# Edge-placement ranks taken from the SBUF copy, with the ordering moved between engines, and a retimed vector pipeline in the per-unit message sums of the last layer

A Trainium2 kernel in raw Bass, reviewed for correctness before it was run.

## The reference

~~~python
import numpy as np
import jax
import jax.numpy as jnp
def _softmax(x, axis=-1):
    return jax.nn.softmax(x, axis=axis)
def _gelu(x):
    return jax.nn.gelu(x, approximate=True)
def _silu(x):
    return jax.nn.silu(x)
def _sigmoid(x):
    return jax.nn.sigmoid(x)
def _layernorm(x, axis=-1, eps=1e-05):
    m = jnp.mean(x, axis=axis, keepdims=True)
    v = jnp.var(x, axis=axis, keepdims=True)
    return (x - m) / jnp.sqrt(v + eps)
def _scatter_add(tgt, idx, src, axis=0):
    return tgt.at[idx].add(src)
def _segment_sum(src, seg, n):
    return jax.ops.segment_sum(src, seg, n)
kernel_name = 'mk_gnn_resnorm_d2_gnn_r8_c9614d'
def setup_inputs(seed: int=0):
    np.random.seed(seed)
    _w = jnp.asarray
    def _rec_inputs():
        import jax
        import jax.numpy as jnp
        _gk = jax.random.key(seed)
        x = -0.000202 + 1 * jax.random.normal(jax.random.fold_in(_gk, 1), (12500, 64), jnp.float32)
        src = jax.random.randint(jax.random.fold_in(_gk, 2), (200000,), 0, 12500, jnp.int32)
        dst = jax.random.randint(jax.random.fold_in(_gk, 3), (200000,), 0, 12500, jnp.int32)
        _o = jnp.argsort(dst, stable=True)
        src = src[_o]
        dst = dst[_o]
        edge_attr_32 = 0.000155561 + 1.00019 * jax.random.normal(jax.random.fold_in(_gk, 12), (200000, 32), jnp.float32)
        edge_weight = jax.random.uniform(jax.random.fold_in(_gk, 14), (200000,), jnp.float32, 0.0, 0.999999)
        edge_weight_n2 = jax.random.uniform(jax.random.fold_in(_gk, 15), (200000,), jnp.float32, 0.0, 0.999999)
        return (x, src, dst, edge_attr_32, edge_weight, edge_weight_n2)
    x, src, dst, edge_attr_32, edge_weight, edge_weight_n2 = _rec_inputs()
    def _L0_gnn_setup():
        import jax, jax.numpy as jnp
        import numpy as np
        N = 12500
        E = 150000
        F = 64
        D = 32
        G = 64
        EPS = 1e-05
        NEG_SLOPE = 0.01
        def _cgconv(x, src, dst, attr, Wf, bf, Ws, bs):
            z = jnp.concatenate([x[dst], x[src], attr], axis=-1)
            m = jax.nn.sigmoid(z @ Wf + bf) * jax.nn.softplus(z @ Ws + bs)
            agg = jax.ops.segment_sum(m, dst, num_segments=N)
            return agg + x
        def _graph_norm(x, batch, w, b, ms):
            cnt = jax.ops.segment_sum(jnp.ones((N,), x.dtype), batch, num_segments=G)
            cnt = jnp.maximum(cnt, 1.0)[:, None]
            mean = jax.ops.segment_sum(x, batch, num_segments=G) / cnt
            out = x - mean[batch] * ms
            var = jax.ops.segment_sum(out * out, batch, num_segments=G) / cnt
            std = jnp.sqrt(var + EPS)
            return w * out / std[batch] + b
        def _leaky_relu(x):
            return jnp.where(x >= 0, x, NEG_SLOPE * x)
        key = jax.random.key(seed)
        ks = jax.random.split(key, 16)
        Z = 2 * F + D
        s = 1.0 / np.sqrt(Z)
        inp = {'x': jax.random.normal(ks[0], (N, F), dtype=jnp.float32), 'index': jax.random.randint(ks[1], (2, E), 0, N, dtype=jnp.int64), 'attr': jax.random.normal(ks[2], (E, D), dtype=jnp.float32), 'batch': jnp.sort(jax.random.randint(ks[3], (N,), 0, G, dtype=jnp.int64)), 'Wf1': jax.random.uniform(ks[4], (Z, F), jnp.float32, -s, s), 'bf1': jax.random.uniform(ks[5], (F,), jnp.float32, -s, s), 'Ws1': jax.random.uniform(ks[6], (Z, F), jnp.float32, -s, s), 'bs1': jax.random.uniform(ks[7], (F,), jnp.float32, -s, s), 'gw1': jnp.ones((F,), jnp.float32), 'gb1': jnp.zeros((F,), jnp.float32), 'gm1': jnp.ones((F,), jnp.float32), 'Wf2': jax.random.uniform(ks[8], (Z, F), jnp.float32, -s, s), 'bf2': jax.random.uniform(ks[9], (F,), jnp.float32, -s, s), 'Ws2': jax.random.uniform(ks[10], (Z, F), jnp.float32, -s, s), 'bs2': jax.random.uniform(ks[11], (F,), jnp.float32, -s, s), 'gw2': jnp.ones((F,), jnp.float32), 'gb2': jnp.zeros((F,), jnp.float32), 'gm2': jnp.ones((F,), jnp.float32)}
        return inp
    _L0_gnn_all = _L0_gnn_setup()
    _L0_gnn_in = {k: v for k, v in _L0_gnn_all.items() if k in ('Wf1', 'bf1', 'Ws1', 'bs1', 'gw1', 'gb1', 'gm1', 'Wf2', 'bf2', 'Ws2', 'bs2', 'gw2', 'gb2', 'gm2')}
    del _L0_gnn_all
    def _L1_gnn_setup():
        import jax, jax.numpy as jnp
        import numpy as np
        N, E, D_IN, D_OUT = (8192, 131072, 64, 64)
        EPS = 1e-08
        key = jax.random.key(seed)
        ks = jax.random.split(key, 8)
        h = jax.random.normal(ks[0], (N, D_IN), dtype=jnp.float32)
        edge_index = jax.random.randint(ks[1], (2, E), 0, N, dtype=jnp.int64 if jax.config.jax_enable_x64 else jnp.int32)
        adj_v = jax.random.uniform(ks[2], (E,), dtype=jnp.float32)
        deg_v = jax.random.uniform(ks[3], (E,), dtype=jnp.float32)
        W = jax.random.normal(ks[4], (D_IN, D_OUT), dtype=jnp.float32) / np.sqrt(D_IN)
        b = jax.random.normal(ks[5], (D_OUT,), dtype=jnp.float32) * 0.01
        deg_coeff = jnp.array([0.5, 0.0], dtype=jnp.float32)
        coeff_param = jnp.zeros((3,), dtype=jnp.float32)
        scale_param = 2.0 * jnp.ones((1,), dtype=jnp.float32)
        return {'h': h, 'edge_index': edge_index, 'adj_v': adj_v, 'deg_v': deg_v, 'W': W, 'b': b, 'deg_coeff': deg_coeff, 'coeff_param': coeff_param, 'scale_param': scale_param}
    _L1_gnn_all = _L1_gnn_setup()
    _L1_gnn_in = {k: v for k, v in _L1_gnn_all.items() if k in ('W', 'b', 'deg_coeff', 'coeff_param', 'scale_param')}
    del _L1_gnn_all
    return {'x': x, 'src': src, 'dst': dst, 'edge_attr_32': edge_attr_32, 'edge_weight': edge_weight, 'edge_weight_n2': edge_weight_n2, 'L0_gnn_Wf1': _L0_gnn_in['Wf1'], 'L0_gnn_bf1': _L0_gnn_in['bf1'], 'L0_gnn_Ws1': _L0_gnn_in['Ws1'], 'L0_gnn_bs1': _L0_gnn_in['bs1'], 'L0_gnn_gw1': _L0_gnn_in['gw1'], 'L0_gnn_gb1': _L0_gnn_in['gb1'], 'L0_gnn_gm1': _L0_gnn_in['gm1'], 'L0_gnn_Wf2': _L0_gnn_in['Wf2'], 'L0_gnn_bf2': _L0_gnn_in['bf2'], 'L0_gnn_Ws2': _L0_gnn_in['Ws2'], 'L0_gnn_bs2': _L0_gnn_in['bs2'], 'L0_gnn_gw2': _L0_gnn_in['gw2'], 'L0_gnn_gb2': _L0_gnn_in['gb2'], 'L0_gnn_gm2': _L0_gnn_in['gm2'], 'L1_gnn_W': _L1_gnn_in['W'], 'L1_gnn_b': _L1_gnn_in['b'], 'L1_gnn_deg_coeff': _L1_gnn_in['deg_coeff'], 'L1_gnn_coeff_param': _L1_gnn_in['coeff_param'], 'L1_gnn_scale_param': _L1_gnn_in['scale_param']}
def reference(x, src, dst, edge_attr_32, edge_weight, edge_weight_n2, L0_gnn_Wf1, L0_gnn_bf1, L0_gnn_Ws1, L0_gnn_bs1, L0_gnn_gw1, L0_gnn_gb1, L0_gnn_gm1, L0_gnn_Wf2, L0_gnn_bf2, L0_gnn_Ws2, L0_gnn_bs2, L0_gnn_gw2, L0_gnn_gb2, L0_gnn_gm2, L1_gnn_W, L1_gnn_b, L1_gnn_deg_coeff, L1_gnn_coeff_param, L1_gnn_scale_param):
    import jax
    import jax.numpy as jnp
    def _L0_gnn_ref(x, index, attr, batch, Wf1, bf1, Ws1, bs1, gw1, gb1, gm1, Wf2, bf2, Ws2, bs2, gw2, gb2, gm2):
        import jax, jax.numpy as jnp
        import numpy as np
        N = 12500
        E = 150000
        F = 64
        D = 32
        G = 64
        EPS = 1e-05
        NEG_SLOPE = 0.01
        def _cgconv(x, src, dst, attr, Wf, bf, Ws, bs):
            z = jnp.concatenate([x[dst], x[src], attr], axis=-1)
            m = jax.nn.sigmoid(z @ Wf + bf) * jax.nn.softplus(z @ Ws + bs)
            agg = jax.ops.segment_sum(m, dst, num_segments=N)
            return agg + x
        def _graph_norm(x, batch, w, b, ms):
            cnt = jax.ops.segment_sum(jnp.ones((N,), x.dtype), batch, num_segments=G)
            cnt = jnp.maximum(cnt, 1.0)[:, None]
            mean = jax.ops.segment_sum(x, batch, num_segments=G) / cnt
            out = x - mean[batch] * ms
            var = jax.ops.segment_sum(out * out, batch, num_segments=G) / cnt
            std = jnp.sqrt(var + EPS)
            return w * out / std[batch] + b
        def _leaky_relu(x):
            return jnp.where(x >= 0, x, NEG_SLOPE * x)
        src, dst = (index[0], index[1])
        h = _leaky_relu(_graph_norm(_cgconv(x, src, dst, attr, Wf1, bf1, Ws1, bs1), batch, gw1, gb1, gm1))
        h = _leaky_relu(_graph_norm(_cgconv(h, src, dst, attr, Wf2, bf2, Ws2, bs2), batch, gw2, gb2, gm2))
        return h
    def _L1_gnn_ref(h, edge_index, adj_v, deg_v, W, b, deg_coeff, coeff_param, scale_param):
        import jax, jax.numpy as jnp
        import numpy as np
        N, E, D_IN, D_OUT = (8192, 131072, 64, 64)
        EPS = 1e-08
        n_nodes = h.shape[0]
        Wh = h @ W + b
        row, col = (edge_index[0], edge_index[1])
        sc = jax.nn.softplus(deg_coeff[0] * deg_v + deg_coeff[1])
        Wr = Wh[row]
        Wc = Wh[col]
        dot = jnp.sum(Wr * Wc, axis=-1)
        nr = jnp.sqrt(jnp.sum(Wr * Wr, axis=-1))
        nc = jnp.sqrt(jnp.sum(Wc * Wc, axis=-1))
        sim = dot / jnp.maximum(nr * nc, EPS)
        sim_pos = jax.nn.relu(sim)
        sim_neg = -jax.nn.relu(-sim)
        no_diag = (row != col).astype(Wh.dtype)
        base = adj_v * sc * no_diag
        prop_pos = jax.ops.segment_sum((base * sim_pos)[:, None] * Wc, row, num_segments=n_nodes)
        prop_neg = jax.ops.segment_sum((base * sim_neg)[:, None] * Wc, row, num_segments=n_nodes)
        coeff = jax.nn.softmax(coeff_param)
        scale = jax.nn.softplus(scale_param)
        return scale * (coeff[0] * prop_pos + coeff[1] * prop_neg + coeff[2] * Wh)
    edge_index = jnp.stack([src, dst])
    batch0 = jnp.zeros((12500,), jnp.int32)
    x = _layernorm(x + _L0_gnn_ref(x, edge_index, edge_attr_32, batch0, L0_gnn_Wf1, L0_gnn_bf1, L0_gnn_Ws1, L0_gnn_bs1, L0_gnn_gw1, L0_gnn_gb1, L0_gnn_gm1, L0_gnn_Wf2, L0_gnn_bf2, L0_gnn_Ws2, L0_gnn_bs2, L0_gnn_gw2, L0_gnn_gb2, L0_gnn_gm2), axis=-1)
    x = _layernorm(x + _L1_gnn_ref(x, edge_index, edge_weight, edge_weight_n2, L1_gnn_W, L1_gnn_b, L1_gnn_deg_coeff, L1_gnn_coeff_param, L1_gnn_scale_param), axis=-1)
    return x
_drawn_inputs = setup_inputs
def setup_inputs(seed=0):
    import zlib
    import numpy as np
    out = dict(_drawn_inputs(seed))
    spreads = {'L0_gnn_gw1': (1.0, 0.2),
     'L0_gnn_gb1': (0.0, 0.337),
     'L0_gnn_gm1': (1.0, 0.2),
     'L0_gnn_gw2': (1.0, 0.2),
     'L0_gnn_gb2': (0.0, 0.1),
     'L0_gnn_gm2': (1.0, 0.2),
     'L1_gnn_coeff_param': (0.0, 0.279)}
    factors = {'edge_weight_n2': 3.626,
     'L0_gnn_bf1': 8.0,
     'L0_gnn_bs1': 8.0,
     'L0_gnn_bf2': 8.0,
     'L0_gnn_bs2': 8.0,
     'L1_gnn_b': 6.838}
    for name, (base, spread) in spreads.items():
        noise = np.random.default_rng([zlib.crc32(name.encode()), seed]).standard_normal(out[name].shape)
        drawn = base * np.exp(spread * noise) if base else spread * noise
        out[name] = jnp.asarray(drawn.astype(out[name].dtype))
    for name, factor in factors.items():
        out[name] = (out[name] * factor).astype(out[name].dtype)
    return out
~~~

## The kernel before

This version passed the check below.

Parts that the change does not touch are left out, as marked.

~~~python
from contextlib import ExitStack
import numpy as np
import concourse.bass as bass
from concourse import mybir
P = 128
N, E, D, DA = 12500, 200000, 64, 32
TILES = 4
COLS = TILES * P
NT = -(-N // P)
NP = NT * P
GROUPS = 2 * (-(-E // (4 * COLS)))
PAIRS = GROUPS // 2
NB = 4
TRIPS = GROUPS // NB
HALF = GROUPS * COLS
EP = 2 * HALF
SLOTS = 2 * TILES
CH = 7
CHUNKS = NT // CH
CP = CHUNKS // 2
CW = CH * D
SEARCH = 448
AHEAD = 1
PADS_FROM = (N - (P - 1) * NT) * D
PAD_HALF = (NT * D - PADS_FROM) // 2
CLASSES = 4
CB = CLASSES * NT
RW = D + 3
WEIGHT_AT, NORM_AT, ROW_AT = D, D + 1, D + 2
PARTS = 4
PART = 2 * P
UNIT = PARTS * PART
NU = 8
UNITS = -(-(EP // PART + NT) // (PARTS * NU)) * NU
IDS = UNITS * PARTS // P
UTRIPS = UNITS // NU
BROWS = UNITS * UNIT
ZB = 32 * RW
ZW = ZB
BCLEARS = BROWS // P * RW // ZB
MAGIC = 1.5 * 2.0 ** 23
ZI = 28 * D
CLEARS = EP // P * D // ZI
GATE_MIN = -44.0
EPS = 1e-5
SIM_EPS = 1e-8
SLOPE = 0.01
assert GROUPS % NB == 0 and NT % (2 * CH) == 0 and SEARCH * SEARCH == EP and N > (P - 1) * NT
assert IDS * P == UNITS * PARTS and IDS <= 2 * TILES
assert BCLEARS * ZB * P == BROWS * RW and BCLEARS >= TRIPS and PAD_HALF <= ZW >= ZI and NU == 2 * NB
ALU = mybir.AluOpType
ACT = mybir.ActivationFunctionType
AX = mybir.AxisListType
# ... lines 54 to 57 left out
class Steps:
    def __init__(self, engine, sem):
        self.engine, self.sem, self.total, self.k, self.at = engine, sem, 0, 0, 0
    def begin(self, trip=0, per=0):
        self.at, self.k = self.total + trip * per, 0
    def end(self, trips=1, per=None):
        assert per is None or per == self.k, (per, self.k)
        self.total += trips * self.k
        self.at, self.k = self.total, 0
    def then(self, instruction):
# ... lines 68 to 70 left out
def gnn(nc, x, dst_rows, dst_blocks, dst_prev, block_last, seam_dst, src_g, dst_e, adj_e, deg_e,
        attr_t, conv, W, b, deg_coeff, coeff_param, scale_param, out):
    with ExitStack() as ctx:
        def sb(name, shape, dt=F32):
            return ctx.enter_context(nc.sbuf_tensor(name, shape, dt))
        def psum(name, shape):
            return ctx.enter_context(nc.psum_tensor(name, shape, F32))
        def sem(name):
            return ctx.enter_context(nc.semaphore(name))
# ... lines 80 to 83 left out
        def dram(name, shape, dt=F32):
            return nc.dram_tensor(name, shape, dt).ap()
# ... lines 86 to 127 left out
        H = sb("H", [P, NT * D])
        X = sb("X", [P, NT * D])
# ... lines 130 to 145 left out
        G = sb("G", [P, NB, SLOTS * D])
# ... lines 147 to 176 left out
        x2_t = tile(2, CH * P)[0:D + 1]
        hot = tile(2, SLOTS * NT // 2).rearrange("p b c -> p (b c)").bitcast(BF16).rearrange("p (b c) -> p b c", b=2)
        prefix = tile(5, NT)
        base = tile(CLASSES, NT)
# ... lines 181 to 183 left out
        put = tile(NB, SLOTS, RW)
        ranks = tile(2, CB)
        reached = tile(2, CB)
        sq = tile(SLOTS * D)
        pos = tile(SLOTS)
# ... lines 189 to 200 left out
        ps_inj, ps_g = ps_two[:, 0], ps_two[:, 1]
        ps_pos = psum("ps_pos", [P, COLS])
        ps_gv = psum("ps_gv", [P, 2, 2, COLS])
        ps_out = psum("ps_out", [P, COLS])
        s_nodes = sem("x_loaded")
        s_search = sem("search_inputs_loaded")
# ... lines 207 to 284 left out
        s_below = two("ranks_ready")
        s_ranked = two("ranks_used")
        s_reached = two("ranks_copied")
        s_pidx = sem("put_idx_ready")
# ... lines 289 to 291 left out
        s_added = each("group_scattered")
        s_unit = [sem(f"unit_loaded_{i}") for i in range(NU)]
        s_onehot = sem("row_onehot_ready")
        s_att = sem("row_onehot_turned")
# ... lines 296 to 303 left out
        by_two = [s_bidx, s_pnodes, s_stage, s_gnodes, s_hcopy, s_lnv, s_lnr, s_z, s_zt, s_ztc, s_wh, s_whc,
                  s_result, s_injt, s_scan, s_gt, s_xs, s_gates, s_fold, s_soft, s_lns, s_msg,
                  s_sumt, s_turned, s_sums, s_wt, s_hot, s_counted, *s_below, *s_ranked, *s_reached, s_pidx, s_sq, s_norm,
                  s_put, s_onehot, s_att, s_atc, s_wr, s_n2, s_nn, s_dotted, s_wm, s_outs, s_hadd]
        by_sp = [s_ahead_st, s_table, s_out_st, s_stored]
# ... lines 309 to 314 left out
        def put_done(engine, rnd, h, buf):
            if rnd or not at_start(h):
                engine.wait_ge(s_scat[buf], scattered(rnd, h) - 16 * CH)
        def tabled(rnd, h, back=0):
# ... lines 319 to 328 left out
        def udone(h, buf, back=0):
            return h * NU + (buf + 1 + NB - back)
        def put_free(engine, h, buf):
            if not at_start(h):
                engine.wait_ge(s_added[buf], h * (16 * SLOTS))
        def at_start(h):
            return isinstance(h, int) and h == 0
        def all_trips(engine, body, trips):
            body(0)
            with engine.Fori(1, trips) as i:
                body(i)
        def chunk(h, buf):
# ... lines 341 to 352 left out
        def turned(ap, j):
            return ap.rearrange("p (q j) -> p q j", j=TILES)[:, :, j]
        def pipeline(engine, *stages, steps=None, per=0, n=NB, trips=TRIPS, peel=0):
            def step(i, buf):
                for stage_, lag in stages:
                    h = i + (buf - lag) // n
                    if not isinstance(h, int) or 0 <= h < trips:
                        stage_(h, (buf - lag) % n)
            lags = [lag for _, lag in stages]
            head, tail = max(1, -(-max(lags) // n)) + peel, trips + min(0, *lags) // n
            if steps:
                steps.begin()
# ... lines 365 to 368 left out
            with engine.Fori(head, tail) as i:
                if steps:
                    steps.begin(i - head, per)
                for buf in range(n):
                    step(i, buf)
            if steps:
                steps.end(tail - head, per)
                steps.begin()
            for k in range(n * tail, n * trips + max(lags)):
                step(k // n, k % n)
            if steps:
# ... lines 380 to 382 left out
        def _(sp):
# ... lines 384 to 420 left out
            for layer in range(3):
# ... lines 422 to 450 left out
                if layer == 2:
                    pipeline(sp, (load_rows, -2), (load_flags, -1))
                    break
                load_ahead(0, 1)
                load_attr(0, 0)
                pipeline(sp, (load_rows, -2), (load_ahead, -2), (load_attr, -1), (load_flags, -1), (store_sums, 4))
                for buf in range(2):
                    sp.wait_ge(s_stored[buf], stored(layer, TRIPS - 1, 2))
# ... lines 459 to 470 left out
            def load_unit(h, buf):
                if not at_start(h):
                    sp.wait_ge(s_wm, udone(h, buf, NU))
                load(rows[buf], bucket_units[ds(h * NU + buf, 1)].rearrange("u p q c -> p (u q) c"), s_unit[buf])
            pipeline(sp, (load_unit, 0), n=NU, trips=UTRIPS)
            with sp.Fori(0, CP) as i:
                for buf in range(2):
# ... lines 478 to 482 left out
        def _(pool):
# ... lines 484 to 516 left out
            def put_column(layer, h, buf, c):
                if c == 0:
                    wait(s_pnodes, cdone(layer, h, buf))
                    wait(s_stage, cdone(layer, h, buf))
                if layer == 0 and buf == 0 and c == 0 and at_start(h):
                    gather_ahead(CP // 2, CP)
                    for half in range(2):
# ... lines 524 to 527 left out
            for layer in range(3):
                stages = []
                for c in range(CH):
                    if layer == 0:
                        stages.append((lambda h, buf, c=c: find_column(h, buf, c), 0))
                    stages.append((lambda h, buf, c=c: put_column(layer, h, buf, c), 0 if layer else 3))
                pipeline(pool, *stages, n=2, trips=CP)
                table_in = (x, h_d, wh_d)[layer]
                if layer:
# ... lines 537 to 576 left out
        def _(pe):
# ... lines 578 to 585 left out
            for layer in range(2):
# ... lines 587 to 607 left out
                def turn_sums(h, buf):
                    pe.wait_ge(s_sumt, done(layer, h, buf))
                    pe.wait_ge(s_sums, done(layer, h, buf, 1))
                    for j in range(TILES):
                        mm = pe.transpose(ps_out[:, j * P:(j + 1) * P], turned(sum_t[:, buf % 2], j), ident[:])
                    mm.then_inc(s_turned, 1)
                def count(h, buf):
                    pe.wait_ge(s_hot, done(0, h, buf))
                    for k in range(2):
                        mm = pe.matmul(ps_pos[:, 0:CB], ones_b[:], hot[:, buf % 2, k * CB:(k + 1) * CB],
                                       start=at_start(h) and buf + k == 0,
                                       stop=isinstance(h, int) and (h, buf, k) == (TRIPS - 1, NB - 1, 1))
                    mm.then_inc(s_counted, 1)
                pipeline(pe, (turn_rows, 0), (products, 1), (turn_sums, 3), *([(count, 2)] if layer == 0 else []))
                pe.wait_ge(s_part, 2 * layer + 1)
                pe.matmul(ps_out[:, 0:CW], ones[:], total[:], start=True, stop=True).then_inc(s_tot, 1)
                pe.wait_ge(s_part, 2 * layer + 2)
                pe.matmul(ps_out[:, 0:D], ones[:], stat[:, 2], start=True, stop=True).then_inc(s_tot, 1)
            with pe.Fori(0, CP) as i:
                for buf in range(2):
                    pe.wait_ge(s_z, cdone(0, i, buf))
                    pe.wait_ge(s_ztc, cdone(0, i, buf, 1))
                    pe.sem_inc(s_petick, 1)
                    for c in range(CH):
                        mm = pe.transpose(ps_gv[0:D, 0, c // TILES, c % TILES * P:(c % TILES + 1) * P],
                                          z[:, buf, c * D:(c + 1) * D], ident[:])
                    mm.then_inc(s_zt, 1)
                    pe.wait_ge(s_ztc, cdone(0, i, buf))
                    pe.wait_ge(s_whc, cdone(0, i, buf, 1))
                    for c in range(CH):
                        mm = pe.matmul(ps_out[:, c * D:(c + 1) * D], x2_t[:, buf, c * P:(c + 1) * P], w_lin[:],
                                       start=True, stop=True)
                    mm.then_inc(s_wh, 1)
            pe.wait_ge(s_prefix, 1)
            pe.wait_ge(s_stage, cdone(2, CP - 1, 1))
            pe.wait_ge(s_whc, cdone(0, CP - 1, 1))
            for c in range(IDS):
                to = (ps_out, ps_pos)[c // TILES]
                mm = pe.transpose(to[:, c % TILES * P:(c % TILES + 1) * P], part_bucket[:, c:c + 1].to_broadcast([P, P]),
                                  ident[:])
            mm.then_inc(s_bxs, 1)
            ps_rank = (ps_pos, ps_out)
            flat_base = base.rearrange("p c t -> p (c t)")
            def place(h, buf):
                def rank(k):
                    if k or buf or not at_start(h):
                        if k:
                            pe.wait_ge(s_reached[0], done(0, h, buf))
                        else:
                            pe.wait_ge(s_reached[1], done(0, h, buf, 1))
                        if buf or not at_start(h):
                            pe.wait_ge(s_ranked[k], done(0, h, buf, 1))
                        pe.matmul(ps_rank[k][:, 0:CB], last_row, reached[:, 1 - k], start=True, stop=False)
                    else:
                        pe.wait_ge(s_parts, 2)
                        pe.matmul(ps_rank[k][:, 0:CB], last_row, flat_base, start=True, stop=False)
                    return pe.matmul(ps_rank[k][:, 0:CB], upto[:], hot[:, buf % 2, k * CB:(k + 1) * CB],
                                     start=False, stop=True)
                turn_inj(2, h, buf)
                pe.wait_ge(s_hot, done(1, h, buf))
                rank(0).then_inc(s_below[0], 1)
                pe.wait_ge(s_scan, done(2, h, buf))
                pe.wait_ge(s_sq, done(0, h, buf, 1))
                for j in range(TILES):
                    mm = pe.transpose(ps_g[:, j * P:(j + 1) * P], turned(xd_t[:, buf % 2], j), ident[:])
                mm.then_inc(s_wt, 1)
                rank(1).then_inc(s_below[1], 1)
            pipeline(pe, (place, 0))
            turned_ps = ps_gv.rearrange("p b k (t e) -> p b (k t) e", e=P)
            summed = [t[:, 0:PARTS * D].rearrange("p (q f) -> p q f", q=PARTS) for t in (ps_pos, ps_out)]
            def turn_marks(h, buf):
                pe.wait_ge(s_onehot, udone(h, buf))
                pe.wait_ge(s_atc, udone(h, buf, 2))
                for k in range(SLOTS):
                    mm = pe.transpose(turned_ps[:, buf % 2, k], onehot[:, buf % NB, k], ident[:])
                mm.then_inc(s_att, 1)
            buckets = []
            wh_flat = wh_rows.rearrange("p t f -> p (t f)")
            def pick(h, buf):
                if buf % 2 == 0:
                    pe.wait_ge(s_parts, 1)
                    buckets[:] = nc.values_load_multi_w_load_instructions(
                        bucket_at[0:1, 0, ds(h * (PARTS * NU) + PARTS * buf, 2 * PARTS)], engines=(mybir.EngineType.PE,),
                        min_val=0, max_val=(NT - 1) * (D + 1),
                        skip_runtime_bounds_check_because="a count of bucket ends, at most NT - 1")[1]
                    pe.wait_ge(s_whn, 1)
                pe.wait_ge(s_atc, udone(h, buf))
                pe.wait_ge(s_dotted, udone(h, buf, 1))
                for k in range(SLOTS):
                    col = k % TILES * (D + 1)
                    mm = pe.matmul(ps_two[:, k // TILES, col:col + D + 1], onehot_t[:, buf % 2, k],
                                   wh_flat[:, ds(buckets[PARTS * (buf % 2) + k // 2], D + 1)], start=True, stop=True)
                mm.then_inc(s_wr, 1)
            def sum_unit(h, buf):
                pe.wait_ge(s_wm, udone(h, buf))
                pe.wait_ge(s_hadd, udone(h, buf, 2))
                for k in range(SLOTS):
# ... lines 705 to 707 left out
            for buf in range(2):
                turn_marks(0, buf)
            pipeline(pe, (pick, 0), (sum_unit, 1), (turn_marks, -2), n=NU, trips=UTRIPS)
        @block.scalar
        def _(act):
# ... lines 713 to 715 left out
            def clear_rows(i):
                for buf in range(2):
                    if not at_start(i):
                        act.wait_ge(s_cleared[buf], i * 16)
                    act.dma_start(inj_rows[:, ds(i * (2 * ZI) + buf * ZI, ZI)],
# ... lines 721 to 736 left out
            for layer in range(2):
# ... lines 738 to 750 left out
                def copy_sums(h, buf):
                    act.wait_ge(s_turned, done(layer, h, buf))
                    act.wait_ge(s_stored[buf % 2], stored(layer, h, buf, 1))
                    nc.scalar.copy(sums[:, buf % 2], ps_out[:]).then_inc(s_sums, 1)
                def clear_part(k):
                    act.dma_start(bucket_parts[:, ds(k * ZB, ZB)], zeros[:, 0:ZB]).then_inc(s_bclr, 16)
                def clear_bucket(h, buf):
                    if buf == 0:
                        clear_part(h)
                nc.scalar.preload_act_table_set("natural_log_exp_and_others")
                pipeline(act, (copy_rows, 0), (copy_sums, 3), (gates, 1), *([(clear_bucket, 0)] if layer == 0 else []),
                         steps=steps, per=3 * NB)
                if layer == 0:
                    for k in range(TRIPS, BCLEARS):
                        clear_part(k)
                for half in range(2):
                    act.wait_ge(s_centred, 2 * layer + half + 1)
                    nc.scalar.activation(squares[:, halves[half]], H[:, halves[half]],
                                         ACT.Square).then_inc(s_squared, 1)
                act.wait_ge(s_var, layer + 1)
                nc.scalar.activation(stat[:, 4], stat[:, 4], ACT.Sqrt).then_inc(s_std, 1)
                if layer == 0:
                    with act.Fori(0, CP) as i:
                        for buf in range(2):
                            wait(s_stage, cdone(1, i, buf))
                            nc.scalar.copy(H[:, chunk(i, buf)], stage[:, buf]).then_inc(s_hcopy, 1)
                    continue
                with act.Fori(0, CP) as i:
                    for buf in range(2):
                        act.wait_ge(s_lnv, cdone(0, i, buf))
                        nc.scalar.activation(small[:, buf, 2], small[:, buf, 2], ACT.Sqrt).then_inc(s_lnr, 1)
                        wait(s_z, cdone(0, i, buf))
                        nc.scalar.copy(H[:, chunk(i, buf)], z[:, buf]).then_inc(s_hcopy, 1)
                        act.wait_ge(s_zt, cdone(0, i, buf))
                        act.wait_ge(s_wh, cdone(0, i, buf, 2))
                        for k, n in ((0, TILES * P), (1, (CH - TILES) * P)):
                            c = nc.scalar.copy(x2_t[0:D, buf, k * COLS:k * COLS + n], ps_gv[0:D, 0, k, 0:n])
                        c.then_inc(s_ztc, 1)
                        act.wait_ge(s_wh, cdone(0, i, buf))
                        put_done(act, 2, i, buf)
                        act.wait_ge(s_table[buf], tabled(1, i, 1))
                        nc.scalar.copy(stage[:, buf], ps_out[:, 0:CW]).then_inc(s_stage, 1)
                        nc.scalar.copy(wh_rows[:, ccols(i, buf), 0:D], by_node(ps_out[:, 0:CW])).then_inc(s_whc, 1)
            def copy_ranks(h, buf):
                for k, ranks_now in enumerate((ps_pos, ps_out)):
                    act.wait_ge(s_below[k], done(0, h, buf))
                    nc.scalar.copy(reached[:, k], ranks_now[:, 0:CB]).then_inc(s_reached[k], 1)
                    if k == 0:
                        fill_put(h, buf)
            def fill_put(h, buf):
                act.wait_ge(s_wt, done(0, h, buf))
                put_free(act, h, buf)
                cols = ds(h * (NB * SLOTS) + buf * SLOTS, SLOTS)
                nc.scalar.copy(put[:, buf, :, 0:D], by_node(ps_g))
                act.wait_ge(s_norm, done(0, h, buf, 1))
                nc.scalar.activation(sq, ps_g, ACT.Square).then_inc(s_sq, 1)
                nc.scalar.copy(put[:, buf, :, WEIGHT_AT], weight[:, cols])
                nc.scalar.copy(put[:, buf, :, ROW_AT], row_of[:, cols]).then_inc(s_put, 1)
            pipeline(act, (copy_ranks, 0))
            act.wait_ge(s_base, 1)
            nc.scalar.activation(by_node(X[:]), wh_rows[:, :, 0:D], ACT.Square).then_inc(s_whsq, 1)
            def make_marks(h, buf):
                act.wait_ge(s_unit[buf], h * 16 + 16)
                act.wait_ge(s_outs, udone(h, buf, NB))
                row_now = rows[buf].rearrange("p q (j f) -> p (q j) f", f=RW)[:, :, ROW_AT]
                for k in range(SLOTS):
                    away = nc.scalar.activation(onehot[:, buf % NB, k], lane[:], ACT.Abs, bias=row_now[:, k:k + 1])
                steps.then(away)
                both = onehot[:, buf % NB].rearrange("p k e -> p (k e)")
                nc.scalar.activation(both, both, ACT.Relu, bias=1.0, scale=-1.0).then_inc(s_onehot, 1)
            def copy_marks(h, buf):
                act.wait_ge(s_att, udone(h, buf))
                act.wait_ge(s_wr, udone(h, buf, 2))
                nc.scalar.copy(onehot_t[:, buf % 2].rearrange("p k e -> p (k e)"),
                               ps_gv[:, buf % 2].rearrange("p k c -> p (k c)")).then_inc(s_atc, 1)
            def roots(h, buf):
                act.wait_ge(s_n2, udone(h, buf))
                nc.scalar.activation(dots[:, 1], dots[:, 1], ACT.Sqrt).then_inc(s_nn, 1)
            steps.begin()
            for buf in range(3):
                make_marks(0, buf)
            steps.end()
            copy_marks(0, 0)
            pipeline(act, (copy_marks, -1), (roots, 0), (make_marks, -3), steps=steps, per=NU, n=NU, trips=UTRIPS)
            with act.Fori(0, CP) as i:
                for buf in range(2):
                    act.wait_ge(s_lnv, cdone(1, i, buf))
                    nc.scalar.activation(small[:, buf, 2], small[:, buf, 2], ACT.Sqrt).then_inc(s_lnr, 1)
        @block.vector
        def _(dve):
            v = nc.vector
            steps = Steps(dve, s_dve)
# ... lines 843 to 909 left out
            dve.wait_ge(s_nodes, 32)
            pipeline(dve, (find_block, 0), (find_edge, 1), (stage_x, 2), steps=steps, per=2 * (CH + 2 + CH + 1 + 7),
                     n=2, trips=CP, peel=1)
            steps.begin()
            f, e = first[:, 0:NT], first[:, 1:NT + 1]
# ... lines 915 to 971 left out
            def mark_buckets(rnd, h, buf):
# ... lines 973 to 976 left out
                for k in range(SLOTS):
                    mark = v.tensor_scalar(hot[:, buf % 2, k * NT:(k + 1) * NT], lane[:, 0:NT], ids[:, k:k + 1], None,
                                           ALU.is_equal)
                mark.then_inc(s_hot, 1)
            def start_buckets():
                dve.wait_ge(s_counted, done(0, TRIPS - 1, NB - 1))
                counts = ps_pos[:, 0:CB].rearrange("p (c t) -> p c t", t=NT)
                total_, parts_, ends, starts, junk_ = (prefix[:, k] for k in range(5))
                then(v.tensor_reduce(total_, counts.rearrange("p c t -> p t c"), AX.X, ALU.add))
# ... lines 986 to 1001 left out
            for layer in range(2):
# ... lines 1003 to 1022 left out
                def mark(h, buf):
                    mark_buckets(0, h, buf)
                pipeline(dve, (carry, 0), (messages, 2), (fold, 1), *([(mark, 1)] if layer == 0 else []))
                def stage_get(h, buf):
                    v.tensor_scalar(get_nodes[:, buf], last_idx[:, ccols(h, buf)], 0.0, None,
# ... lines 1028 to 1054 left out
                dve.wait_ge(s_tot, 2 * layer + 1)
                then(v.tensor_reduce(stat[:, 0], ps_out[:, 0:CW].rearrange("p (c f) -> p f c", f=D), AX.X, ALU.add))
                then(v.scalar_tensor_tensor(stat[:, 1], stat[:, 0], -1.0 / N, norm_w[:, layer, 2], ALU.mult, ALU.mult))
                for half in range(2):
# ... lines 1059 to 1063 left out
                                         ALU.add))
                dve.wait_ge(s_centred, 2 * layer + 2)
                v.tensor_tensor(stat[:, 2], stat[:, 2], stat[:, 7], ALU.add).then_inc(s_part, 1)
                dve.wait_ge(s_tot, 2 * layer + 2)
                then(v.tensor_tensor(stat[:, 3], stat[:, 1], stat[:, 1], ALU.mult))
                then(v.scalar_tensor_tensor(stat[:, 3], stat[:, 3], float(N - NP), ps_out[:, 0:D], ALU.mult, ALU.add))
                v.tensor_scalar(stat[:, 4], stat[:, 3], 1.0 / N, EPS, ALU.mult, ALU.add).then_inc(s_var, 1)
                dve.wait_ge(s_std, layer + 1)
                then(v.reciprocal(stat[:, 5], stat[:, 4]))
                then(v.tensor_tensor(stat[:, 6], stat[:, 5], norm_w[:, layer, 0], ALU.mult))
                steps.end()
                with dve.Fori(0, CP) as i:
                    steps.begin(i, 4 if layer == 0 else 20)
                    for buf in range(2):
                        hc = H[:, chunk(i, buf)]
                        stage_idx(layer + 1, i, buf)
                        then(v.tensor_tensor(by_node(tmp[:]), by_node(hc), across(stat[:, 6], CH), ALU.mult))
                        then(v.tensor_tensor(by_node(tmp[:]), by_node(tmp[:]), across(norm_w[:, layer, 1], CH), ALU.add))
                        if layer == 0:
                            dve.wait_ge(s_table[buf], tabled(0, i, 1))
                            dve.wait_ge(s_hcopy, cdone(0, i, buf, 2))
                            v.scalar_tensor_tensor(stage[:, buf], tmp[:], SLOPE, tmp[:], ALU.mult,
                                                   ALU.max).then_inc(s_stage, 1)
                            dve.wait_ge(s_stage, cdone(1, i, buf))
                            continue
                        dve.wait_ge(s_zt, cdone(0, i, buf, 2))
                        dve.wait_ge(s_hcopy, cdone(1, i, buf, 2))
                        then(v.scalar_tensor_tensor(z[:, buf], tmp[:], SLOPE, tmp[:], ALU.mult, ALU.max))
                        then(v.tensor_tensor(z[:, buf], z[:, buf], X[:, chunk(i, buf)], ALU.add))
                        layer_norm(z[:, buf], 0, i, buf).then_inc(s_z, 1)
                steps.end(CP, 4 if layer == 0 else 20)
            dve.wait_ge(s_bxs, 1)
            for k, width in enumerate((D + 1, D)):
                for c, table in enumerate((ps_out, ps_pos)):
                    n = min(COLS, IDS * P - c * COLS)
                    turn = v.tensor_scalar(bucket_at[0:1, k, c * COLS:c * COLS + n], table[0:1, 0:n], float(width), None,
                                           ALU.mult)
                turn.then_inc(s_parts, 1)
            def place_group(i):
                for buf in range(NB):
                    mark_buckets(1, i, buf)
                    carry_dst(2, i, buf)
                    for k in range(2):
                        dve.wait_ge(s_reached[k], done(0, i, buf))
                        dve.wait_ge(s_hot, done(1, i, buf))
                        v.tensor_tensor(ranks[:, k], (ps_pos, ps_out)[k][:, 0:CB], hot[:, buf % 2, k * CB:(k + 1) * CB],
                                        ALU.mult).then_inc(s_ranked[k], 1)
                        dve.wait_ge(s_ranked[k], done(0, i, buf))
                        then(v.tensor_reduce(pos[:, k * CLASSES:(k + 1) * CLASSES],
                                             ranks[:, k].rearrange("p (c t) -> p c t", t=NT), AX.X, ALU.add))
                    put_free(dve, i, buf)
                    v.tensor_scalar(put_idx[:, buf], pos, 0.0, None, ALU.add).then_inc(s_pidx, 1)
                    dve.wait_ge(s_sq, done(0, i, buf))
                    v.tensor_reduce(put[:, buf, :, NORM_AT], by_node(sq), AX.X, ALU.add).then_inc(s_norm, 1)
            steps.begin()
            place_group(0)
            steps.end()
            with dve.Fori(1, TRIPS) as i:
                steps.begin(i - 1, 2 * NB)
                place_group(i)
            steps.end(TRIPS - 1, 2 * NB)
            dve.wait_ge(s_whc, cdone(0, CP - 1, 1))
            v.scalar_tensor_tensor(by_node(H[:]), wh_rows[:, :, 0:D], coef[:, 10:11], by_node(H[:]), ALU.mult,
                                   ALU.add).then_inc(s_base, 1)
            dve.wait_ge(s_base, 1)
            dve.wait_ge(s_whsq, 1)
            v.tensor_reduce(wh_rows[:, :, D], by_node(X[:]), AX.X, ALU.add).then_inc(s_whn, 1)
            def weigh(h, buf):
                flat = rows[buf].rearrange("p q (j f) -> p (q j) f", f=RW)
                now = flat.rearrange("p (a j) f -> p a j f", a=2)
                picked = ps_two[:, :, 0:TILES * (D + 1)].rearrange("p a (j f) -> p a j f", f=D + 1)
                def two_halves(t):
                    return t.rearrange("p (a j) -> p a j", a=2)
                dve.wait_ge(s_wr, udone(h, buf))
                dve.wait_ge(s_unit[buf], h * 16 + 16)
                then(v.tensor_tensor(two_halves(dots[:, 0]), picked[:, :, :, D], now[:, :, :, NORM_AT], ALU.mult))
                v.tensor_scalar(dots[:, 1], dots[:, 0], SIM_EPS * SIM_EPS, None, ALU.max).then_inc(s_n2, 1)
                v.tensor_tensor(prod.rearrange("p (a j) f -> p a j f", a=2), picked[:, :, :, 0:D], now[:, :, :, 0:D],
                                ALU.mult).then_inc(s_dotted, 1)
                dve.wait_ge(s_dotted, udone(h, buf))
                then(v.tensor_reduce(dots[:, 2], prod, AX.X, ALU.add))
                dve.wait_ge(s_nn, udone(h, buf))
                then(v.reciprocal(dots[:, 3], dots[:, 1]))
                then(v.tensor_tensor(dots[:, 2], dots[:, 2], dots[:, 3], ALU.mult))
                then(v.tensor_scalar(dots[:, 4], dots[:, 2], 0.0, coef[:, 11:12], ALU.max, ALU.mult))
                then(v.scalar_tensor_tensor(dots[:, 5], dots[:, 2], coef[:, 9:10], dots[:, 4], ALU.mult, ALU.add))
                then(v.tensor_tensor(dots[:, 6], dots[:, 5], flat[:, :, WEIGHT_AT], ALU.mult))
                dve.wait_ge(s_outs, udone(h, buf, 2))
                v.tensor_tensor(w_msg[:, buf % 2], flat[:, :, 0:D], along(dots[:, 6], D), ALU.mult).then_inc(s_wm, 1)
            summed = [t[:, 0:PARTS * D].rearrange("p (q f) -> p q f", q=PARTS) for t in (ps_pos, ps_out)]
            homes = []
            def add_unit(h, buf):
                if buf % 2 == 0:
                    dve.wait_ge(s_parts, 2)
                    homes[:] = nc.values_load_multi_w_load_instructions(
                        bucket_at[0:1, 1, ds(h * (PARTS * NU) + PARTS * buf, 2 * PARTS)], engines=(mybir.EngineType.DVE,), min_val=0,
                        max_val=(NT - 1) * D,
                        skip_runtime_bounds_check_because="a count of bucket ends, at most NT - 1")[1]
                dve.wait_ge(s_outs, udone(h, buf))
                for q in range(PARTS):
                    home = H[:, ds(homes[PARTS * (buf % 2) + q], D)]
                    add = v.tensor_tensor(home, home, summed[buf % 2][:, q], ALU.add)
                    if q < PARTS - 1:
                        then(add)
                add.then_inc(s_hadd, 1)
                dve.wait_ge(s_hadd, udone(h, buf))
            pipeline(dve, (weigh, 0), (add_unit, 2), steps=steps, per=10 * NU, n=NU, trips=UTRIPS)
            with dve.Fori(0, CP) as i:
                steps.begin(i, 14 - 2)
                for buf in range(2):
                    layer_norm(H[:, chunk(i, buf)], 1, i, buf).then_inc(s_result, 1)
                steps.end(CP, 12)
_OUT = (N, D)
def kernel(**inputs):
    import concourse.bacc as bacc
    from concourse.bass_utils import run_bass_kernel_spmd
    a = {k: np.asarray(w) for k, w in inputs.items()}
    def edges(w, fill):
        padded = np.full((EP,) + w.shape[1:], fill, w.dtype)
        padded[:E] = w
        return padded
    def by_slot(w):
        return np.ascontiguousarray(w.reshape(2, GROUPS, P, TILES).transpose(2, 1, 3, 0).reshape(P, -1))
    x = np.zeros((NP, D), a["x"].dtype)
    x[:N] = a["x"]
    src, dst = edges(a["src"], 0), edges(a["dst"], N)
    dst_prev = np.concatenate([np.full(1, -1, dst.dtype), dst[:-1]])
    dst_prev[HALF] = -1
    attr = edges(a["edge_attr_32"], 0).reshape(2, GROUPS, COLS, DA).transpose(1, 0, 3, 2)
    arrays = {
        "x": x, "dst_rows": dst.reshape(P, EP // P), "dst_blocks": dst.reshape(SEARCH, SEARCH),
        "dst_prev": dst_prev.reshape(P, EP // P), "block_last": dst.reshape(SEARCH, SEARCH)[:, -1].reshape(1, SEARCH),
        "seam_dst": dst[HALF:HALF + 1].reshape(1, 1), "src_g": by_slot(src),
        "dst_e": by_slot(dst),
        "adj_e": by_slot(edges(a["edge_weight"], 0)), "deg_e": by_slot(edges(a["edge_weight_n2"], 0)),
        "attr_t": attr.reshape(GROUPS, 2 * DA, COLS),
    }
    for layer in (1, 2):
        for name in ("Wf", "bf", "Ws", "bs", "gw", "gb", "gm"):
            w = a[f"L0_gnn_{name}{layer}"]
            arrays[f"{name}{layer}"] = w if w.ndim == 2 else w.reshape(1, -1)
    arrays["W"] = a["L1_gnn_W"]
    for name in ("b", "deg_coeff", "coeff_param", "scale_param"):
        arrays[name] = a[f"L1_gnn_{name}"].reshape(1, -1)
    arrays = {k: np.ascontiguousarray(w) for k, w in arrays.items()}
    nc = bacc.Bacc("TRN2", target_bir_lowering=False, num_devices=1)
    ap = {k: nc.dram_tensor(f"in_{k}", w.shape, mybir.dt.from_np(w.dtype), kind="ExternalInput").ap()
          for k, w in arrays.items()}
    out = nc.dram_tensor("out", [NP, D], F32, kind="ExternalOutput").ap()
    conv = [[ap[f"{name}{layer}"] for name in ("Wf", "bf", "Ws", "bs", "gw", "gb", "gm")] for layer in (1, 2)]
    gnn(nc, ap["x"], ap["dst_rows"], ap["dst_blocks"], ap["dst_prev"], ap["block_last"], ap["seam_dst"],
        ap["src_g"], ap["dst_e"], ap["adj_e"], ap["deg_e"], ap["attr_t"], conv, ap["W"], ap["b"],
# ... lines 1216 to 1219 left out
~~~

## The change

In the placement phase, VectorE multiplies the bucket one-hots by the ranks that ScalarE has already copied into `reached`, so VectorE no longer reads `ps_pos` and `ps_out` there. TensorE then need not wait for `s_ranked` before it refills `ps_pos` and `ps_out`, and ScalarE takes that wait before it overwrites `reached`. In the unit phase, `add_unit` follows `weigh` by one unit where it followed by two, so sums reach `H` and free their PSUM bank sooner.

~~~diff
--- before.py
+++ after.py
@@ -654,10 +654,8 @@
                         if k:
                             pe.wait_ge(s_reached[0], done(0, h, buf))
                         else:
                             pe.wait_ge(s_reached[1], done(0, h, buf, 1))
-                        if buf or not at_start(h):
-                            pe.wait_ge(s_ranked[k], done(0, h, buf, 1))
                         pe.matmul(ps_rank[k][:, 0:CB], last_row, reached[:, 1 - k], start=True, stop=False)
                     else:
                         pe.wait_ge(s_parts, 2)
                         pe.matmul(ps_rank[k][:, 0:CB], last_row, flat_base, start=True, stop=False)
@@ -793,8 +791,9 @@
                         nc.scalar.copy(wh_rows[:, ccols(i, buf), 0:D], by_node(ps_out[:, 0:CW])).then_inc(s_whc, 1)
             def copy_ranks(h, buf):
                 for k, ranks_now in enumerate((ps_pos, ps_out)):
                     act.wait_ge(s_below[k], done(0, h, buf))
+                    act.wait_ge(s_ranked[k], done(0, h, buf, 1))
                     nc.scalar.copy(reached[:, k], ranks_now[:, 0:CB]).then_inc(s_reached[k], 1)
                     if k == 0:
                         fill_put(h, buf)
             def fill_put(h, buf):
@@ -1105,9 +1104,9 @@
                     carry_dst(2, i, buf)
                     for k in range(2):
                         dve.wait_ge(s_reached[k], done(0, i, buf))
                         dve.wait_ge(s_hot, done(1, i, buf))
-                        v.tensor_tensor(ranks[:, k], (ps_pos, ps_out)[k][:, 0:CB], hot[:, buf % 2, k * CB:(k + 1) * CB],
+                        v.tensor_tensor(ranks[:, k], reached[:, k], hot[:, buf % 2, k * CB:(k + 1) * CB],
                                         ALU.mult).then_inc(s_ranked[k], 1)
                         dve.wait_ge(s_ranked[k], done(0, i, buf))
                         then(v.tensor_reduce(pos[:, k * CLASSES:(k + 1) * CLASSES],
                                              ranks[:, k].rearrange("p (c t) -> p c t", t=NT), AX.X, ALU.add))
@@ -1166,9 +1165,9 @@
                     if q < PARTS - 1:
                         then(add)
                 add.then_inc(s_hadd, 1)
                 dve.wait_ge(s_hadd, udone(h, buf))
-            pipeline(dve, (weigh, 0), (add_unit, 2), steps=steps, per=10 * NU, n=NU, trips=UTRIPS)
+            pipeline(dve, (weigh, 0), (add_unit, 1), steps=steps, per=10 * NU, n=NU, trips=UTRIPS)
             with dve.Fori(0, CP) as i:
                 steps.begin(i, 14 - 2)
                 for buf in range(2):
                     layer_norm(H[:, chunk(i, buf)], 1, i, buf).then_inc(s_result, 1)
~~~

## The check

The check is the build for the chip, then a run in the instruction-level simulator with its race detector on. The run must end, and the outputs must be finite and agree with the reference within bounds. The ways it can end:

A. it passes
B. a data race: two accesses to the same memory (SBUF, PSUM or DRAM) that nothing orders, a PSUM bank conflict among them
C. a semaphore race: a wait that different increments can meet, or an increment or clear that is not ordered with a wait and can change what the wait sees
D. deadlock or hang: instructions wait on each other for ever, whether the build finds the cycle, the simulator stops, or the run times out
E. NaN or inf turns up in an output or on the way
F. wrong values: finite, but they differ from the reference by more than the check allows
G. a read of memory that was never written or still holds another tile's data, or an access out of bounds
H. the build refuses the kernel: no space, an operand or instruction that the hardware rules do not allow, or a check of the builder such as low-precision accumulation
I. the chip stops the program with an error

## The review, before the run

**`ps_pos` and `ps_out` in placement.** After the change their only reader is ScalarE's copy into `reached`.
- `rank(1)` of group g waits for `s_reached[0]` of g, so `ps_pos` is free for `rank(0)` of g+1.
- `rank(0)` of g+1 waits for `s_reached[1]` of g, so `ps_out` is free for the later `rank(1)`.
- The first group waits for `s_parts` 2, after VectorE's reads of both banks.

Safe.

**`reached`.** ScalarE writes it; TensorE and VectorE read it.
- VectorE waits for `s_reached[k]` before it reads.
- Before the next write, ScalarE waits for `s_below[k]`. That increment comes after TensorE's last use of the old copy in program order.
- ScalarE also waits for `act.wait_ge(s_ranked[k], done(0, h, buf, 1))`, which covers VectorE's read.
- `s_hot` of g+1 is itself raised after VectorE has waited for `s_ranked` of g, so the wait removed from TensorE was already implied.

Shapes match at `[P, CB]` with CB = 392, and the data is the fp32 copy of the same numbers.

**Start value of the new wait.** It is unguarded at group 0, as are the `s_sq` and `s_norm` waits with `back=1`. `s_ranked` stands in the same `by_two` list as those two. Safe.

**Deadlock in placement.** ScalarE at g needs `s_ranked` of g-1, which needs `s_reached` of g-1, already raised, and otherwise only signals of groups up to g-1. No cycle.

**Handover to the unit phase.** `s_base` and `s_wm` come from VectorE after it finished placement, so later writes of `onehot` and of the two banks are ordered.

**Unit-phase semaphores at lag 1.** VectorE runs `weigh(u)`, then `add_unit(u-1)`.
- `add_unit(u-1)` needs `s_outs` of u-1. TensorE raises it right after `pick(u)`, and `weigh(u)` has already needed `pick(u)`.
- `sum_unit(u-1)` needs `s_wm` of u-1 and `s_hadd` of u-3, both earlier.
- ScalarE's `make_marks(u+3)` needs `s_outs` of u-1, which also arrives.

No hang, and the two sum banks still alternate.

**Step counts.** `weigh` has seven `then` calls and `add_unit` has three. Each loop body still holds eight of both, so `per=10 * NU` = 80 holds.

**Registers in `add_unit`: least trusted.** `homes` is loaded only under `if buf % 2 == 0`, for the pair buf and buf+1. The odd unit reuses it through `homes[PARTS * (buf % 2) + q]`.

At lag 2, body step 0 runs `add_unit(i-1, 6)`, which loads, and step 1 runs `add_unit(i-1, 7)`. Each pair stays in one trip. At lag 1, step 0 runs `add_unit(i-1, 7)` and step 7 runs `add_unit(i, 6)`. The pair (6, 7) now straddles the loop's back edge.

The body under `engine.Fori(head, tail)` is traced once. When its step 0 is traced, the Python list `homes` holds the values from the peeled `add_unit(0, 6)`. The load traced later in the body at `add_unit(i, 6)` returns other values, and Python's list assignment creates no loop-carried register. So on every trip, step 0 uses the homes of unit 7.
- i = 1 is right, because it handles unit 7 itself.
- i = 2..27 adds units 15, 23, …, 215 at unit 7's buckets.
- The tail call after the loop uses the body's last load, so unit 223 is right.

UNITS = 224 and UTRIPS = 28, so 26 units are affected. With about 2041 edges in a bucket and 256 in a part, roughly 208 units hold data. About 25 of them, near 12% of the edges, are summed into the wrong node tiles.

The stale offsets are valid columns of `H`, so nothing goes out of bounds. The adds stay serialised by `then` and `s_hadd`, so no race is raised. About 25 buckets lose roughly half their messages, and unit 7's buckets gain all of them. The final layer norm does not hide that.

TensorE's `pick` has the same paired load but runs at lag 0, so its pairs stay whole.

The remaining doubt is whether the builder objects to a register loaded inside the loop and used after it, or one held across the loop.

Chances: A 5%, B 3%, C 1%, D 2%, E 1%, F 82%, G 2%, H 3%, I 1%.

Forecast: F

## The result

The version gave wrong values.

~~~text
output 0 (12500, 64): relative error 1.121e-01 (under 2e-2 is asked for); farthest at (4315, 27): -1.3641464710235596 for 1.5935592651367188
~~~

## Why

The cause is the last line of the change, `pipeline(dve, (weigh, 0), (add_unit, 1), ...)`, meeting a load in `add_unit` that serves two units at once.

`add_unit` loads only under `if buf % 2 == 0`. It takes `2 * PARTS` = 8 column offsets, four for its own unit and four for the next. The odd unit uses the second four through `homes[PARTS * (buf % 2) + q]`. Inside the loop, the odd member gets its own offsets on every trip when it is traced after its even member in the same body, with no other load between.

With n = 8 and lag 1, `h = i + (buf - lag) // n` gives h = i - 1 and buffer 7 for body step 0. Steps 1 to 7 are `add_unit(i, 0)` to `add_unit(i, 6)`. The pair (6, 7) is therefore cut by the back edge of `engine.Fori(head, tail)`, with head = 1 and tail = 28.

The body is emitted once. When its step 0 is traced, `homes` holds what the peeled `add_unit(0, 6)` loaded before the loop. `homes` must have been filled by then, since `homes = []` would have failed on the index. The load for buffer 6 at step 7 replaces the contents of the Python list, but step 0 has already been emitted with the older values. So every trip's step 0 adds at the homes of unit 7.

Trip i = 1 handles unit 7 and is right. Trips 2 to 27 handle units 15, 23, …, 215 and add them at the wrong columns. The one step after the loop handles unit 223 with the body's last load, which is right. That makes 26 of 224 units, about 25 of them holding data, or roughly 12% of the edges.

The reported place fits. The asserts and `PADS_FROM` imply that partition p holds nodes 98p to 98p + 97, so a bucket is a node number modulo 98. Node 4315 is 44 · 98 + 3, which is bucket 3.

Each of buckets 1 to 3 expects about 2048 edges, so it takes 8 or 9 parts of 256; bucket 0 also holds the 704 padding edges, whose `src` is 0, and takes 11 or 12. Bucket 3 then starts at part 27 to 30 and runs past part 31. Unit 7 is parts 28 to 31, of which at least 30 and 31 are in bucket 3. The worst element lies in a bucket that receives parts of every misdirected unit. The values stay finite because the stale offsets are valid columns of `H`. No race is raised because `then` and `s_hadd` still order the adds.

No repair is shown. The smallest is to restore `(add_unit, 2)` (not run together with the other edits). At lag 2, body steps 0 and 1 are `add_unit(i - 1, 6)` and `add_unit(i - 1, 7)`, so each pair loads and uses inside one trip. That removes the cause. To keep lag 1, every unit could load its own `PARTS` offsets and index `homes[q]` (not run).

The placement edits (`reached[:, k]` as the operand and the moved `s_ranked` wait) have no part in this by reading. `reached` is an fp32 copy of the same ranks, and both of its readers are waited for before it is written again. No run tests those edits alone.

The exact size 1.121e-01 is not derived here. The definition of the measure is not printed, and one worst element is one data point.

## On a chip

Yes, by the code: the emitted program itself adds those units at unit 7's offsets, so a chip running it would put the same messages on the wrong nodes. The offsets are valid columns and the adds are ordered, so nothing shown would report an error there. No chip run is shown.

## The review in hindsight

The review named the cause and the letter. The step that decided it was to write out which `add_unit` call falls on body step 0 at lag 2 and at lag 1, and to note that "Python's list assignment creates no loop-carried register". It also checked the other paired load, `pick`, and found it whole at lag 0.

One estimate was loose: "About 25 buckets lose roughly half their messages, and unit 7's buckets gain all of them." A unit's four parts can straddle two buckets, so more than 25 buckets lose something and many lose less. Unit 7's parts 28 to 31 lie in bucket 3, or in buckets 2 and 3, because bucket 0 with its padding edges takes 11 or 12 parts and buckets 1 and 2 take 8 or 9 each. Counting that out would have predicted which nodes are hit hardest, and the reported node 4315 is one of them.

## What to carry to other kernels

When the lag of a pipeline stage changes, look for state that the stage carries from one call to the next in Python: a list of loaded values, or a load done only for even buffers. Write out which call falls on the first and the last step of the traced loop body. If the body is traced once, each load returns new values, and a load is at the last step while its use is at the first, the use is bound to the value from before the loop on every trip. Semaphore counts and step counts can all still be right, so a run may show it in nothing but the values.
